# A change to a kernel

A Trainium2 kernel in Tile. Each change is traced through the code before it is run; then its result is given, and at the end why.

## The inputs

The reference program's inputs, by name, type and shape:

~~~text
x: float32 [32, 128, 512]
ctx_2048: float32 [32, 128, 512]
mask_Bx1xSxS2_ff0: float32 [32, 1, 128, 128]
L0_xattn_Wq: float32 [512, 512]
L0_xattn_bq: float32 [512]
L0_xattn_Wk: float32 [512, 128]
L0_xattn_bk: float32 [128]
L0_xattn_Wv: float32 [512, 128]
L0_xattn_bv: float32 [128]
L0_xattn_Wo: float32 [512, 512]
L0_xattn_bo: float32 [512]
L0_xattn_gamma: float32 [512]
L0_xattn_beta: float32 [512]
L1_xattn_ln1_w: float32 [512]
L1_xattn_ln1_b: float32 [512]
L1_xattn_ln2_w: float32 [512]
L1_xattn_ln2_b: float32 [512]
L1_xattn_maa_x: float32 [512]
L1_xattn_maa_w1: float32 [512, 160]
L1_xattn_maa_w2: float32 [5, 32, 512]
L1_xattn_maa_stack: float32 [5, 512]
L1_xattn_time_decay: float32 [512]
L1_xattn_decay_w1: float32 [512, 64]
L1_xattn_decay_w2: float32 [64, 512]
L1_xattn_faaaa: float32 [32, 16]
L1_xattn_Wr: float32 [512, 512]
L1_xattn_Wk: float32 [512, 512]
L1_xattn_Wv: float32 [512, 512]
L1_xattn_Wg: float32 [512, 512]
L1_xattn_Wo: float32 [512, 512]
L1_xattn_gn_w: float32 [512]
L1_xattn_gn_b: float32 [512]
L1_xattn_ffn_maa_k: float32 [512]
L1_xattn_ffn_maa_r: float32 [512]
L1_xattn_ffn_Wk: float32 [512, 512]
L1_xattn_ffn_Wr: float32 [512, 512]
L1_xattn_ffn_Wv: float32 [512, 512]
~~~

## The kernel

This version passes the check below. Parts that the changes do not touch are left out, as marked.

~~~python
from contextlib import ExitStack
from functools import partial
import concourse.bass as bass
import concourse.tile as tile
from concourse import mybir
from concourse._compat import with_exitstack
F32 = mybir.dt.float32
AF = mybir.ActivationFunctionType
ALU = mybir.AluOpType
AX = mybir.AxisListType
PSUM = bass.MemoryType.PSUM
P = 128
B = 32
T = 128
E = 512
KC = E // P
G = 2
N = G * T
NG = B // G
S = 16
HC = P // S
# ... lines 22 to 24 left out
SWITCH = 0.17
WHEN = {}
def place(name):
    parts = name.split("_")
    at = next((i for i in range(1, len(parts)) if parts[i].isdigit()), None)
    if at is None or at == len(parts) - 1 and parts[0] == "pprev":
        return 0, parts[0]
    return int(parts[at]), " ".join(parts[:at] + parts[at + 1 :])
class Cell:
    def __init__(self, tag, shape, name, t=None):
        self.tag, self.shape, self.name, self.t = tag, shape, name, t
        self.group, self.key = place(name) if tag else (0, None)
        self.uses = []
    def __call__(self):
        return self.t
class Step:
    def __init__(self, eng, work, fn, due, mode):
        self.eng, self.work, self.fn, self.due, self.mode = eng, work, fn, due, mode
        self.before, self.behind, self.fresh = set(), [], []
# ... lines 44 to 49 stand in the diff
        self.pools, self.steps, self.begun, self.turns = {}, [], {}, True
    def tag(self, name, bufs, space=None):
        kw = {} if space is None else {"space": space}
        pool = self.ctx.enter_context(self.tc.tile_pool(name=name, bufs=bufs, **kw))
        self.pools[name] = (pool, bufs, [])
    def cell(self, tag, shape, name):
        return Cell(tag, shape, name)
    def add(self, eng, work, fn, r=(), w=(), due=0.0, mode="full", of=None, move=0.0):
        s = Step(eng, work, fn, due, mode)
        names = [c if isinstance(c, tuple) else (c, "") for c in tuple(w) + tuple(r)]
        at = place(of) if of else next((c.group, f"{c.key} {p}".strip()) for c, p in names if c.key)
        s.move = move
        s.group, s.key = at[0], f"{eng} {at[1]}"
        s.due = s.group + WHEN.get(s.key, due - s.group)
        for cells, writes in ((r, False), (w, True)):
            for c in cells:
                c, part = c if isinstance(c, tuple) else (c, None)
                if writes and c.t is None and c not in s.fresh:
                    s.fresh.append(c)
                for p0, w0, s0 in c.uses:
                    if (writes or w0) and s0 is not s and s0.end is None and (p0 is None or part is None or p0 == part):
                        s.before.add(s0)
                c.uses.append((part, writes, s))
        for s0 in s.before:
            s0.behind.append(s)
        self.steps.append(s)
        return s
    def _places(self, s):
        at, gone, taken = 0.0, [], {}
# ... lines 79 to 85 stand in the diff
            pool, bufs, live = self.pools[c.tag]
            taken[c.tag] = taken.get(c.tag, 0) + 1
            if len(live) + taken[c.tag] <= bufs:
                continue
            best = None
            for o in live:
# ... lines 92 to 97 left out
            at = max(at, best[0] + 0.1)
            gone.append(best[1])
        return at, gone
    def _turns(self):
# ... lines 102 to 105 left out
        for s in self.steps:
            for c in s.fresh:
                by_tag.setdefault(c.tag, {}).setdefault(c, []).append(s.due)
        self.begun = {tag: 0 for tag in by_tag}
        for cells in by_tag.values():
            for i, c in enumerate(sorted(cells, key=lambda c: min(cells[c]))):
                c.turn = i
    def give_out(self):
        self.turns and self._turns()
# ... lines 115 to 117 left out
        for s in self.steps:
            if not s.before:
                ready[s.eng].append(s)
        todo, mode, wire = len(self.steps), "full", 0.0
        line, first = sorted([s for s in self.steps if s.eng != "SP"], key=lambda s: s.due), 0
        while todo:
# ... lines 124 to 126 left out
            for e, ss in ready.items():
                pick = None
                for s in ss:
                    if s.eng != "SP" and s.due > line[first].due + self.AHEAD:
                        continue
                    at = free[e]
                    for s0 in s.before:
                        at = max(at, s0.end + (0.0 if s0.eng == e else self.AFTER[s0.eng]))
# ... lines 135 to 137 left out
                    at = max(at, room)
# ... lines 139 to 145 left out
            _, at, s = best
            turn = SWITCH if s.eng == "PE" and s.mode != mode else 0.0
            if s.eng == "PE":
                mode = s.mode
            for c in self._places(s)[1]:
                self.pools[c.tag][2].remove(c)
            for c in s.fresh:
                if c.t is None:
                    pool, bufs, live = self.pools[c.tag]
# ... lines 155 to 171 left out
def mm(n, times=1, share=1):
    return times * max(0.00084 * n, 0.1) * 2 / share
def dve(n, per=1.06):
    return 0.14 + per * n / 1000
def act(n):
    return 0.19 + 0.8 * n / 1000
def pool_(n):
    return 0.08 + 2.3 * n / 1000
def flat(t):
    return t.rearrange("p b t -> p (b t)")
def whole(t):
    return t.rearrange("p c b t -> p (c b t)")
def mat(t):
    return t.rearrange("p d h -> p (d h)")
@with_exitstack
def xattn_rwkv_kernel(
# ... lines 188 to 200 left out
    rows: bass.AP,
    cols: bass.AP,
# ... lines 203 to 214 left out
    consts: bass.AP,
    evens: bass.AP,
    out: bass.AP,
):
    nc = tc.nc
    cp = ctx.enter_context(tc.tile_pool(name="cp", bufs=1))
    dram = ctx.enter_context(tc.tile_pool(name="dram", bufs=1, space=bass.MemoryType.DRAM))
    ident = cp.tile([P, P], F32, name="ident")
    col = cp.tile([P, NV, KC], F32, name="col")
    eps = cp.tile([P, 1], F32, name="eps")
    power = cp.tile([P, 1], F32, name="power")
    prevT = cp.tile([P, KC, B, 2], F32, name="prevT")
    nc.sync.dma_start(ident, consts[:, 35, :])
    nc.sync.dma_start(col, cols)
    nc.vector.memset(eps, 1e-5)
    nc.gpsimd.memset(power, -0.5)
    def load_w(w, width, name, pool, eng):
        t = pool.tile([P, KC, width], F32, name=name)
        eng.dma_start(t, w.rearrange("(c p) m -> p c m", p=P))
# ... lines 234 to 240 stand in the diff
        def stats():
            nc.vector.bn_stats(st(), x())
            nc.vector.bn_aggr(mv(), st())
            nc.vector.tensor_scalar_mul(mv()[:, 0:1], mv()[:, 0:1], -1.0)
        def root():
            nc.gpsimd.tensor_scalar_add(sd()[:, 0:1], mv()[:, 1:2], epsv)
            nc.gpsimd.tensor_tensor(sd()[:, 0:1], sd()[:, 0:1], power, ALU.pow)
# ... lines 248 to 285 stand in the diff
        wa = sa.enter_context(tc.tile_pool(name="wa", bufs=1))
        wt = sa.enter_context(tc.tile_pool(name="wt", bufs=3))
        pl = Plan(sa, tc)
# ... lines 289 to 295 stand in the diff
        pl.tag("sc", 1, PSUM)
        pl.tag("po", 1, PSUM)
        pl.tag("g", 3, PSUM)
        wq = load_w(Wq, E, "wq", wa, nc.scalar)
        wk = load_w(Wk, P, "wk", wa, nc.sync)
        wv = load_w(Wv, P, "wv", wa, nc.sync)
        wo = load_w(Wo0, E, "wo", wa, nc.scalar)
        bk_sb = wa.tile([P, 1], F32, name="bk_sb")
        nc.sync.dma_start(bk_sb, bk)
        ev = wa.tile([P, 2], F32, name="ev")
        nc.sync.dma_start(ev, evens)
        bv_bc = wa.tile([P, P], F32, name="bv_bc")
        nc.sync.dma_start(bv_bc, bv.broadcast_to([P, P]))
        row_bc = wa.tile([P, 3, E], F32, name="row_bc")
        for i in range(3):
            nc.sync.dma_start(row_bc[:, i, :], rows[i : i + 1, :].broadcast_to([P, E]))
        prev_sb = wa.tile([2 * B, E], F32, name="prev_sb")
# ... lines 313 to 330 stand in the diff
                "PE",
                0.1,
                lambda c=c, pt=pt: nc.tensor.transpose(
                    pt()[:, : 2 * B], prev_sb[:, c * P : (c + 1) * P], ident[: 2 * B, : 2 * B]
                ),
                w=[pt],
                due=1.5,
            )
            pl.add(
                "DVE",
                0.2,
                lambda c=c, pt=pt: nc.vector.tensor_copy(prevT[:, c].rearrange("p b r -> p (b r)"), pt()[:, : 2 * B]),
                r=[pt],
                due=1.5,
            )
        def attend(gr):
# ... lines 347 to 351 left out
            for b in range(G):
                bb = gr * G + b
                add("SP", 0.7, lambda b=b, bb=bb: nc.sync.dma_start(xs[b](), x[bb]), w=[xs[b]], due=D - 1.0, move=1.5)
                add(
                    "SP",
# ... lines 357 to 359 left out
                    move=2.0,
                    due=D - 1.0,
                )
                add("SP", 0.7, lambda b=b, bb=bb: nc.sync.dma_start(ms[b](), mask[bb]), w=[ms[b]], due=D - 0.9, move=0.5)
            xT = pl.cell("xT", [P, KC, G, T], f"xT_{gr}")
            for b in range(G):
                pt = pl.cell("g", [P, KC, T], f"pxT_{gr}_{b}")
                def turn(b=b, pt=pt):
# ... lines 368 to 450 left out
            for b in range(G):
                po = pl.cell("po", [P, 4, T], f"po_{gr}_{b}")
                sm = pl.cell("sm", [T, 32], f"sm_{gr}_{b}")
                for gp in range(2):
# ... lines 455 to 457 left out
                    def scores(b=b, gp=gp, sc=sc):
                        for g in range(2):
                            for j in range(4):
                                at = slice(32 * j, 32 * j + 32)
                                nc.tensor.matmul(
                                    sc()[:, j, g].rearrange("p e s -> p (e s)"),
                                    qT()[at, 2 * gp + g, b, :],
                                    kT()[at, b].rearrange("p e s -> p (e s)"),
# ... lines 466 to 468 left out
                    add("PE", mm(N, 8, 4), scores, r=[(qT, 2 * gp), (qT, 2 * gp + 1), kT], w=[sc], due=due, mode="rows")
                    pTs = []
                    for jp in range(2):
                        pr = pl.cell("pr", [T, 8, T], f"pr_{n}_{jp}")
                        mx = pl.cell("mx", [T, 8], f"mx_{n}_{jp}")
                        add(
                            "DVE",
                            dve(1024),
                            lambda b=b, sc=sc, jp=jp, pr=pr: nc.vector.tensor_tensor(
                                pr(),
                                sc()[:, 2 * jp : 2 * jp + 2].rearrange("p j g e s -> p (j g e) s"),
                                ms[b]().unsqueeze(1).broadcast_to([T, 8, T]),
# ... lines 481 to 483 left out
                            w=[pr],
                            due=due,
                        )
                        add(
                            "DVE",
                            dve(1024),
                            lambda pr=pr, mx=mx: nc.vector.tensor_reduce(mx(), pr(), AX.X, ALU.max, negate=True),
                            r=[pr],
                            w=[mx],
                            due=due + 0.01,
                        )
                        for i in range(2):
                            j = 2 * jp + i
# ... lines 497 to 524 stand in the diff
                                nc.tensor.matmul(
                                    po()[32 * j : 32 * j + 32, 2 * gp : 2 * gp + 2, :],
                                    v2()[:, b, j, e].rearrange("p f d -> p (f d)"),
                                    pTs[j]()[:, :, e, :],
                                    start=(e == 0),
                                    stop=(e == 1),
                                )
                    add("PE", mm(N, 8, 4), weigh, r=[v2] + pTs, w=[(po, gp)], due=due, mode="cols")
# ... lines 533 to 569 stand in the diff
                add("SP", 0.7, lambda z=z, bb=bb: nc.sync.dma_start(x1d[bb], z()), r=[z], w=[x1c[bb]], due=due, move=1.5)
        for gr in range(NG):
            attend(gr)
        with tc.manual_schedule():
            pl.give_out()
        w1 = load_w(maa_w1, 160, "w1", cp, nc.scalar)
        w2 = cp.tile([P, E], F32, name="w2")
        nc.scalar.dma_start(w2, maa_w2[0:P, :])
        wd1 = load_w(decay_w1, 64, "wd1", cp, nc.scalar)
        wd2 = cp.tile([P, E], F32, name="wd2")
        nc.scalar.dma_start(wd2[0:64], decay_w2)
        for at in (64, 96):
            nc.scalar.dma_start(wd2[at : at + 32], maa_w2[P:160, :])
        wk1 = load_w(WkT, E, "wk1", cp, nc.scalar)
        wr1 = load_w(WrT, E, "wr1", cp, nc.scalar)
        wo1 = cp.tile([P, KC, E], F32, name="wo1")
        for d in range(S):
            nc.scalar.dma_start(
                wo1[d * HC : (d + 1) * HC], WoT.rearrange("(c h d) m -> d h c m", h=HC, d=S)[d]
            )
        wv1 = cp.tile([P, KC, E], F32, name="wv1")
        wg1 = cp.tile([P, KC, E], F32, name="wg1")
        for src, dst, n in ((WvT, wv1, "v"), (WgT, wg1, "g")):
            for half in range(2):
                tmp = wt.tile([P, 2, E], F32, tag="wtmp", name=f"wtmp_{n}{half}")
                nc.scalar.dma_start(
                    tmp, src.rearrange("(c p) m -> p c m", p=P)[:, 2 * half : 2 * half + 2, :]
                )
                for c in range(2):
                    nc.gpsimd.tensor_copy(
                        dst[:, 2 * half + c].rearrange("p (c d h) -> p c d h", d=S, h=HC),
                        tmp[:, c].rearrange("p (c h d) -> p c d h", h=HC, d=S),
                    )
        fv = load_w(fWvT, E, "fv", cp, nc.scalar)
# ... lines 604 to 606 left out
        rows3 = wa.tile([P, 3, P], F32, name="rows3")
        gcol = cp.tile([P, 2, KC], F32, name="gcol")
        for d in range(S):
            at = slice(d * HC, (d + 1) * HC)
            by_d = consts.rearrange("(h d) n m -> d h n m", d=S)[d]
            nc.scalar.dma_start(rows3[at], by_d[:, 32:35, :])
            nc.scalar.dma_start(
                gcol[at], cols.rearrange("(h d) v c -> d h v c", d=S)[d][:, GNW : GNB + 1, :]
            )
        same_t = wa.tile([P, P], F32, name="same")
        nc.scalar.dma_start(same_t, consts[:, 33, :])
        heads8 = same_t.rearrange("p (h d) -> p h d", d=S)[:, :, 0]
        give = cp.tile([P, 4, 4, HC], F32, name="give")
        nc.vector.memset(give, 0.0)
        for dd in range(4):
            nc.vector.tensor_copy(give[:, dd, dd, :], heads8)
        share = cp.tile([P, KC, S, HC], F32, name="share")
        for c in range(KC):
            nc.vector.tensor_scalar_mul(
                share[:, c], heads8.unsqueeze(1).broadcast_to([P, S, HC]), col[:, U, c : c + 1]
# ... lines 627 to 643 stand in the diff
    pl.tag("g", 3, PSUM)
    add, cell = pl.add, pl.cell
    kx, vx, vd = [], [], []
    for i in range(2):
        t = fix.tile([P, KC, G, T], F32, name=f"kx{i}")
        kx.append(Cell(None, None, f"kx{i}", t=t))
        t = fix.tile([P, KC, 1 + N], F32, name=f"vx{i}")
        nc.gpsimd.memset(t, 0.0)
        vx.append(Cell(None, None, f"vx{i}", t=t))
        vd.append([])
# ... lines 654 to 663 stand in the diff
        nc.vector.memset(t[:, 2 * i : 2 * i + 2], 0.0)
    w4 = Cell(None, None, "w4", t=t)
    def shift(zs, gr, which, wcol, bcol, row, due):
        xn = cell("xn", [P, KC, G, T + 1], f"xn{which}_{gr}")
        sx = cell("sx", [P, KC, G, T], f"sx{which}_{gr}")
        add(
            "ACT",
            0.2,
            lambda: nc.scalar.copy(xn()[:, :, :, 0], prevT[:, :, gr * G : (gr + 1) * G, row]),
            r=zs,
# ... lines 674 to 676 left out
        for c2 in range(0, KC, 2):
            pt = cell("g", [P, 2, G, T], f"pxn{which}_{gr}_{c2}")
            def turn(c2=c2, pt=pt):
                for i in range(2):
                    for b in range(G):
                        nc.tensor.transpose(pt()[:, i, b], zs[b]()[:, (c2 + i) * P : (c2 + i + 1) * P], ident)
            add("PE", 0.43, turn, r=zs, w=[pt], due=due, mode="turn")
            for i in range(2):
                c = c2 + i
                add(
                    "ACT",
                    0.56,
                    lambda c=c, i=i, pt=pt: nc.scalar.activation(
                        xn()[:, c, :, 1:], pt()[:, i], AF.Identity, bias=col[:, bcol, c : c + 1], scale=col[:, wcol, c : c + 1]
                    ),
                    r=[pt],
# ... lines 693 to 695 left out
        for c in range(0, KC, 2):
            add(
                "POOL",
# ... lines 699 to 738 left out
    def project(w, src, m0, m, name, due, to=0):
        pp = cell("g", [P, E], name)
# ... lines 741 to 748 left out
        pp = cell("g", [P, 2, N], name)
# ... lines 750 to 761 left out
    def by_token(src, b, w, name, due):
        pp = cell("g", [P, E], name)
        for c2 in range(0, KC, 2):
            def go(c2=c2):
                for c in (c2, c2 + 1):
                    nc.tensor.matmul(
                        pp(),
                        src()[:, c, b, :],
                        (w() if isinstance(w, Cell) else w)[:, c, :],
# ... lines 771 to 773 left out
            add("PE", mm(E, 2), go, r=[(src, c2), (src, c2 + 1)] + weights(w), w=[pp], due=due)
# ... lines 775 to 777 left out
    def rows_of(gr, which):
        xs = [cell("x" + which, [T, E], f"x1{which}_{gr}_{b}") for b in range(G)]
        for b in range(G):
            bb = gr * G + b
            add("SP", 0.7, lambda b=b, bb=bb: nc.sync.dma_start(xs[b](), x1d[bb]), r=[x1c[bb]], w=[xs[b]], due=gr - 2.0, move=1.5)
        return xs
    def load1(gr):
        g = Group()
        g.gr = gr
        g.xt = rows_of(gr, "t")
        g.st = cell("s0", [P, G, KC, S], f"s0_{gr}")
        for b in range(G):
            bb = gr * G + b
            add(
                "SP",
                0.7,
                lambda b=b, bb=bb: nc.sync.dma_start(
                    g.st()[:, b],
                    s0[bb].rearrange("r e -> (r e)").rearrange("(c p d) -> p c d", c=KC, d=S),
                ),
                w=[(g.st, b)],
                move=2.0,
                due=gr - 1.5,
            )
        return g
    def front(g):
        gr = g.gr
# ... lines 805 to 821 stand in the diff
        hd = cell("hd", [P, N], f"hd_{gr}")
        pp0 = project(w1, xx, 0, P, f"ph0_{gr}", D + 0.15)
        add("ACT", act(N), lambda: nc.scalar.activation(h0(), pp0()[:, :N], AF.Tanh), r=[pp0], w=[h0], due=D + 0.15)
        def x5s(ids, due):
            ts = {i: cell("x5", [P, KC, G, T], f"x5_{gr}_{i}") for i in ids}
            for c2 in range(0, KC, 2):
                if ids[0] < 4:
                    pps = {i: cell("g", [P, 2, N], f"px5_{gr}_{i}_{c2}") for i in ids}
                    at = {(i, c2 + c): (pps[i], c, 32 * i) for i in ids for c in range(2)}
                elif c2 == 0:
                    pps = {c: cell("g", [P, 2, N], f"px5_{gr}_4_{c}") for c in range(2)}
                    at = {(4, c): (pps[c % 2], c // 2, 64 + 32 * (c % 2)) for c in range(KC)}
                wi, hi = (w2, h0) if ids[0] < 4 else (wd2, hd)
                def go(at=at, wi=wi, hi=hi):
                    for (i, c), (pp, half, lo) in sorted(at.items(), key=lambda a: a[0][1]):
# ... lines 837 to 843 left out
                if ids[0] < 4 or c2 == 0:
                    add("PE", mm(N, len(at) // 2), go, r=[hi], w=list(pps.values()), due=due, mode="rows")
                for i in ids:
                    for c in range(c2, c2 + 2):
                        pp, half, _ = at[i, c]
                        add(
                            "DVE",
                            0.48,
                            lambda i=i, c=c, pp=pp, half=half: nc.vector.scalar_tensor_tensor(
                                flat(ts[i]()[:, c]),
# ... lines 854 to 857 left out
                                ALU.mult,
# ... lines 859 to 863 left out
                    add(
                        "POOL",
                        pool_(512),
                        lambda i=i, c2=c2: nc.gpsimd.tensor_add(
                            ts[i]()[:, c2 : c2 + 2].rearrange("p c b t -> p (c b) t"),
                            ts[i]()[:, c2 : c2 + 2].rearrange("p c b t -> p (c b) t"),
                            xn()[:, c2 : c2 + 2, :, 1:].rearrange("p c b t -> p (c b) t"),
                        ),
                        r=[(xn, c2), (xn, c2 + 1)],
                        w=[(ts[i], c2), (ts[i], c2 + 1)],
# ... lines 874 to 876 left out
        def heads(src, w, dst, off, tag, due):
            for c in range(0, KC, 2):
                pp = project2(w, src, c, f"p{tag}_{gr}_{c}", due)
                add(
                    "ACT",
                    act(512),
                    lambda c=c, pp=pp: nc.scalar.copy(
                        (dst()[:, c : c + 2, off:] if off else dst()[:, c : c + 2].rearrange("p c b t -> p c (b t)")), pp()
                    ),
                    r=[pp],
                    w=[(dst, c), (dst, c + 1)],
                    due=due,
                )
        xw, xk = x5s((1, 0), D + 0.25)
# ... lines 891 to 907 stand in the diff
        heads(xv, wv1, g.v, 1, "v", D + 0.6)
        g.vd = vd[gr % 2]
        for c in range(KC):
            def store(c=c):
                for j in range(4):
# ... lines 913 to 915 left out
            add("SP", 2.6, store, r=[(g.v, c)], w=[g.vd[c]], of=f"vd_{gr}_{c}", due=D + 0.6, move=1.0)
        g.r = cell("r", [P, KC, G, T], f"r_{gr}")
        g.rk = [cell("rk", [P, 2, G, T], f"rk_{gr}_{i}") for i in range(2)]
        for c in range(0, KC, 2):
            pp = project2(wr1, xr, c, f"pr_{gr}_{c}", D + 0.7)
            add(
                "ACT",
                act(512),
                lambda c=c, pp=pp: nc.scalar.copy(whole(g.r()[:, c : c + 2]), pp().rearrange("p c n -> p (c n)")),
# ... lines 925 to 928 left out
            add(
                "DVE",
                dve(512),
                lambda c=c, pp=pp: nc.vector.tensor_tensor(
# ... lines 933 to 935 left out
                    ALU.mult,
# ... lines 937 to 942 left out
        g.gt = cell("gt", [P, KC, G, T], f"gt_{gr}")
        for c in range(0, KC, 2):
            pp = project2(wg1, xg, c, f"pg_{gr}_{c}", D + 0.85)
            both = [(g.gt, c), (g.gt, c + 1)]
            add(
                "ACT",
                act(512),
                lambda c=c, pp=pp: nc.scalar.activation(
                    whole(g.gt()[:, c : c + 2]), pp().rearrange("p c n -> p (c n)"), AF.Tanh, scale=0.5
                ),
                r=[pp],
                w=both,
                due=D + 0.85,
            )
            def gates(c=c, pp=pp):
                gc = whole(g.gt()[:, c : c + 2])
                nc.vector.scalar_tensor_tensor(gc, gc, 1.0, pp().rearrange("p c n -> p (c n)"), ALU.add, ALU.mult)
            add("DVE", dve(512), gates, r=[pp], w=both, due=D + 0.85)
        g.ew = cell("ew", [P, KC, G, T], f"ew_{gr}")
        for c2 in range(0, KC, 2):
            pp = cell("g", [P, 2, N], f"pew_{gr}_{c2}")
            def decays(c2=c2, pp=pp):
                for i in range(2):
                    nc.tensor.matmul(
                        pp()[:, i], wd2[0:64, (c2 + i) * P : (c2 + i + 1) * P], hd()[0:64], start=True, stop=True
                    )
            add("PE", mm(N, 2), decays, r=[hd], w=[pp], due=D + 0.95, mode="rows")
            for i in range(2):
                c = c2 + i
                add(
                    "ACT",
                    0.48,
                    lambda c=c, i=i, pp=pp: nc.scalar.activation(
                        flat(g.ew()[:, c]), pp()[:, i], AF.Exp, bias=col[:, TD, c : c + 1]
                    ),
                    r=[pp],
                    w=[(g.ew, c)],
                    due=D + 0.95,
                )
# ... lines 982 to 988 stand in the diff
            k, v, r = g.k, g.v, g.r
            add(
                "ACT",
                act(1016),
                lambda c=c: nc.scalar.activation(
                    w4()[:, :, :, 1:T],
                    g.ew()[:, c, :, 0 : T - 1].unsqueeze(1).broadcast_to([P, 4, G, T - 1]),
# ... lines 996 to 1000 left out
                of=f"w4_{n}",
# ... lines 1002 to 1005 left out
            add(
                "PE",
                mm(N),
                lambda c=c, pd=pd: nc.tensor.matmul(pd()[:, :N], mat(share[:, c]), flat(g.rk[c // 2]()[:, c % 2]), start=True, stop=True),
# ... lines 1010 to 1013 left out
            add(
                "DVE",
                dve(N),
                lambda c=c, own=own, pd=pd: nc.vector.tensor_tensor(
                    own(), pd()[:, :N].rearrange("p (b t) -> p b t", b=G), v()[:, c, 1:].rearrange("p (b t) -> p b t", b=G), ALU.mult
# ... lines 1019 to 1025 left out
            for dd in range(4):
                due = D + 0.06 * dd
                q, e = dd // 2, dd % 2
                if e == 0:
                    kv = cell("kv", [P, 2, 4, G, T], f"kv_{n}_{q}")
# ... lines 1031 to 1064 left out
                ar = cell("ar", [P, 4, N], f"ar_{n}_{dd}")
                tiles.append(ar)
                add(
                    "DVE",
                    2.3,
                    lambda kv=kv, a=a, e=e: nc.vector.tensor_tensor_scan(
                        a().rearrange("p j b t -> p (j b t)"),
                        w4().rearrange("p j b t -> p (j b t)"),
                        kv()[:, e].rearrange("p j b t -> p (j b t)"),
                        0.0,
                        ALU.mult,
                        ALU.add,
                    ),
                    r=[(kv, e), w4],
# ... lines 1079 to 1081 left out
                add(
                    "DVE",
                    dve(1024),
                    lambda c=c, a=a, ar=ar: nc.vector.tensor_tensor(
                        ar(),
                        a().rearrange("p j b t -> p j (b t)"),
                        flat(r()[:, c]).unsqueeze(1).broadcast_to([P, 4, N]),
                        ALU.mult,
                    ),
                    r=[a, (r, c)],
                    w=[ar],
# ... lines 1093 to 1096 left out
                def read_out(d0=dd - 1, tiles=tiles, acc=acc):
                    for d in (d0, d0 + 1):
                        for j in range(4):
                            nc.tensor.matmul(
                                acc()[32 * j : 32 * j + 32, :N],
                                give[:, d].rearrange("p e h -> p (e h)"),
                                tiles[d]()[:, j],
                                start=(d == 0),
# ... lines 1105 to 1111 stand in the diff
                dve(N),
                lambda acc=acc, own=own: nc.vector.tensor_add(flat(own()), acc()[:, :N], flat(own())),
                r=[acc],
                w=[own],
                of=f"raw_{n}",
                due=due,
            )
            add(
                "PE",
                mm(N),
                lambda pc=pc, own=own: nc.tensor.matmul(pc()[:, :N], mat(centre), flat(own()), start=True, stop=True),
                r=[own],
                w=[pc],
                due=due,
            )
            add(
                "ACT",
                act(N),
                lambda c=c, pc=pc: nc.scalar.activation(
                    flat(g.att()[:, c]), pc()[:, :N], AF.Copy, scale=gcol[:, 0, c : c + 1]
                ),
                r=[pc],
# ... lines 1134 to 1140 stand in the diff
        g.rstd = cell("rstd", [P, N], f"rstd_{gr}")
# ... lines 1142 to 1211 stand in the diff
        kk = cell("x5", [P, KC, G, T], f"kk_{gr}")
        fk, fr = [cell("wf", [P, KC, E], f"{n}_{gr}") for n in ("fk", "fr")]
        for f, src in ((fk, fWkT), (fr, fWrT)):
            add(
                "SP",
                0.7,
                lambda f=f, src=src: nc.sync.dma_start(f(), src.rearrange("(c p) m -> p c m", p=P)),
                w=[f],
                move=6.0,
                due=D + 0.5,
            )
        for c in range(0, KC, 2):
            pp = project2(fk, xk, c, f"pkk_{gr}_{c}", D + 0.5)
            both = [(kk, c), (kk, c + 1)]
            add(
                "ACT",
                act(512),
                lambda c=c, pp=pp: nc.scalar.activation(
                    whole(kk()[:, c : c + 2]), pp().rearrange("p c n -> p (c n)"), AF.Relu
                ),
                r=[pp],
                w=both,
                due=D + 0.5,
            )
            add(
                "ACT",
                act(512),
                lambda c=c: nc.scalar.activation(whole(kk()[:, c : c + 2]), whole(kk()[:, c : c + 2]), AF.Square),
                w=both,
                due=D + 0.5,
            )
        for b in range(G):
# ... lines 1244 to 1246 left out
            pr = by_token(xr, b, fr, f"prr_{gr}_{b}", due)
# ... lines 1248 to 1257 left out
            add("POOL", pool_(512), lambda b=b, rr=rr: nc.gpsimd.tensor_add(rr(), rr(), g.x1[b]()), r=[g.x1[b]], w=[rr], due=due)
# ... lines 1259 to 1261 left out
    for gr in range(NG):
# ... lines 1263 to 1268 left out
def _constants(np):
    head = np.kron(np.eye(P // S), np.ones((S, S)))
    at = np.arange(P) % S
# ... lines 1272 to 1281 left out
def kernel(**inputs):
# ... lines 1283 to 1294 left out
    consts, evens = _constants(np)
# ... lines 1296 to 1326 left out
    for name, a in arrays.items():
        a = np.ascontiguousarray(a)
        sent[f"in_{name}_dram"] = a
        args.append(
            nc.dram_tensor(f"in_{name}_dram", a.shape, mybir.dt.from_np(a.dtype), kind="ExternalInput").ap()
        )
    args.append(nc.dram_tensor("out_0_dram", (B, T, E), F32, kind="ExternalOutput").ap())
# ... lines 1334 to 1337 left out
~~~

## The check

Each version is built for the chip and then run in the instruction-level simulator with its race detector on. The run must end, and the outputs must be finite and agree with the reference within bounds. A version can fail by a data race, a semaphore race, a deadlock, NaN or inf, wrong values, a read of memory that it has not written, or a refusal by the build. The simulator fills memory that was never written with NaN and refuses most reads of bytes that still belong to an earlier tile. Tile gives a tile its slot at its first write; tiles of one tag take their slots in the order in which the code first writes them, while other ready work may be reordered; a deadlock over slots is found when the kernel is built.

## Change 1, to the kernel above

~~~diff
--- before.py
+++ after.py
@@ -44,6 +44,7 @@
         self.end = None
 class Plan:
     AHEAD = 0.6
+    FREE = ("g",)
     AFTER = {"PE": 0.25, "DVE": 0.1, "ACT": 0.15, "POOL": 0.12, "SP": 0.0}
     def __init__(self, ctx, tc):
         self.ctx, self.tc = ctx, tc
@@ -79,7 +80,7 @@
         fresh = [c for c in s.fresh if c.t is None]
         for c in fresh:
             taken[c.tag] = taken.get(c.tag, 0) + 1
-        if self.turns and any(c.turn - self.begun[c.tag] >= taken[c.tag] for c in fresh):
+        if self.turns and any(c.tag not in self.FREE and c.turn - self.begun[c.tag] >= taken[c.tag] for c in fresh):
             return None, gone
         taken = {}
         for c in fresh:
@@ -234,7 +235,7 @@
         return t
     x1d = [dram.tile([T, E], F32, name=f"x1d_{b}") for b in range(B)]
     x1c = [Cell(None, None, f"x1d_{b}", t=x1d[b]) for b in range(B)]
-    def norm(pl, x, z, name, epsv, due):
+    def norm(pl, x, z, name, epsv, due, pool=False):
         st = pl.cell("ln_st", [P, nc.vector.BN_STATS_DIM], f"st_{name}")
         mv = pl.cell("ln_mv", [P, nc.vector.BN_AGGR_DIM], f"mv_{name}")
         sd = pl.cell("ln_sd", [P, 2], f"sd_{name}")
@@ -248,38 +249,22 @@
             nc.gpsimd.tensor_tensor(sd()[:, 1:2], mv()[:, 0:1], sd()[:, 0:1], ALU.mult)
         pl.add("DVE", dve(512) + 0.35, stats, r=[x], w=[st, mv], due=due)
         pl.add("POOL", 1.0, root, r=[mv], w=[sd], due=due)
-        pl.add(
-            "POOL",
-            pool_(512),
-            lambda: nc.gpsimd.tensor_scalar(z(), x(), sd()[:, 0:1], sd()[:, 1:2], ALU.mult, ALU.add),
-            r=[x, sd],
-            w=[z],
-            due=due,
-        )
-    def sum_norm(pl, x, z, sm, name, epsv, due):
-        mv = pl.cell("ln_mv", [P, 2], f"mv_{name}")
-        sd = pl.cell("ln_sd", [P, 2], f"sd_{name}")
-        pl.add("POOL", 0.25, lambda: nc.gpsimd.tensor_scalar_mul(mv()[:, 0:1], sm(), -1.0 / E), r=[sm], w=[(mv, 0)], due=due)
+        if pool:
+            pl.add(
+                "POOL",
+                pool_(512),
+                lambda: nc.gpsimd.tensor_scalar(z(), x(), sd()[:, 0:1], sd()[:, 1:2], ALU.mult, ALU.add),
+                r=[x, sd],
+                w=[z],
+                due=due,
+            )
+            return
         pl.add(
             "ACT",
-            0.8,
-            lambda: nc.scalar.activation(z(), x(), AF.Square, bias=mv()[:, 0:1], accum_out=mv()[:, 1:2]),
-            r=[x, (mv, 0)],
-            w=[z, (mv, 1)],
-            due=due,
-        )
-        def root():
-            nc.gpsimd.tensor_scalar(sd()[:, 0:1], mv()[:, 1:2], 1.0 / E, epsv, ALU.mult, ALU.add)
-            nc.gpsimd.tensor_tensor(sd()[:, 0:1], sd()[:, 0:1], power, ALU.pow)
-            nc.gpsimd.tensor_tensor(sd()[:, 1:2], mv()[:, 0:1], sd()[:, 0:1], ALU.mult)
-        pl.add("POOL", 1.0, root, r=[(mv, 0), (mv, 1)], w=[sd], due=due)
-        pl.add(
-            "ACT",
-            0.82,
+            act(512),
             lambda: nc.scalar.activation(z(), x(), AF.Identity, bias=sd()[:, 1:2], scale=sd()[:, 0:1]),
             r=[x, sd],
             w=[z],
-            of=f"zz_{name}",
             due=due,
         )
     with ExitStack() as sa:
@@ -289,7 +274,7 @@
         pl.turns = False
         for tag, bufs in (("x", 6), ("z", 2), ("ct", 2), ("m", 4), ("xT", 2), ("qT", 2), ("kT", 2), ("pr", 3)):
             pl.tag(tag, bufs)
-        for tag, bufs in (("pT", 4), ("oT", 2), ("bc", 2), ("mx", 6), ("sm", 2), ("rs", 2), ("rT", 2)):
+        for tag, bufs in (("pT", 4), ("oT", 3), ("bc", 2), ("mx", 6), ("sm", 2), ("rs", 2), ("rT", 2)):
             pl.tag(tag, bufs)
         for tag in ("ln_st", "ln_mv", "ln_sd"):
             pl.tag(tag, 2)
@@ -313,18 +298,15 @@
         nc.sync.dma_start(prev_sb, prev)
         bq4 = wa.tile([P, KC], F32, name="bq4")
         nc.vector.tensor_scalar_mul(bq4, col[:, BQ], 0.25)
-        sel = wa.tile([32, 4, P], F32, name="sel")
-        nc.vector.memset(sel, 0.0)
-        firsts = consts.rearrange("(k d) n m -> d k n m", d=S)[0]
-        for g in range(4):
-            for j in range(4):
-                at = 8 * j + 2 * g
-                nc.scalar.dma_start(sel[at : at + 2, g, :], firsts[2 * j : 2 * j + 2, 33, :])
         v2s = []
         for i in range(2):
             t = wa.tile([T, G, 4, 2, 2, S], F32, name=f"v2_{i}")
             nc.gpsimd.memset(t, 0.0)
             v2s.append(Cell(None, None, f"v2_{i}", t=t))
+        rds = []
+        for i in range(4):
+            t = dram.tile([4, 8, T], F32, name=f"rd_{i}")
+            rds.append(Cell(None, None, f"rd_{i}", t=t))
         for c in range(KC):
             pt = pl.cell("g", [P, E], f"pprev_{c}")
             pl.add(
@@ -497,28 +479,25 @@
                             pT = pl.cell("pT", [T, 2, 2, T], f"pT_{n}_{j}")
                             pt = pl.cell("g", [T, 4, T], f"ppT_{n}_{j}")
                             pTs.append(pT)
-                            def exps(i=i, pr=pr, mx=mx, h0=8 * j + 4 * gp, sm=sm):
+                            def exps(i=i, pr=pr, mx=mx, h0=16 * gp + 2 * j, sm=sm):
                                 for h in range(4):
                                     nc.scalar.activation(
                                         pr()[:, 4 * i + h, :],
                                         pr()[:, 4 * i + h, :],
                                         AF.Exp,
                                         bias=mx()[:, 4 * i + h : 4 * i + h + 1],
-                                        accum_out=sm()[:, h0 + h : h0 + h + 1],
+                                        accum_out=sm()[:, h0 + 8 * (h // 2) + h % 2 :][:, 0:1],
                                     )
-                            add("ACT", 2.3, exps, r=[mx], w=[(pr, i), (sm, 2 * j + gp)], due=due)
+                            add("ACT", 1.75, exps, r=[mx], w=[(pr, i), (sm, 2 * j + gp)], due=due)
                             def turn(i=i, pr=pr, pt=pt):
                                 for h in range(4):
                                     nc.tensor.transpose(pt()[:, h, :], pr()[:, 4 * i + h, :], ident)
                             add("PE", 0.43, turn, r=[(pr, i)], w=[pt], due=due, mode="turn")
-                            add(
-                                "DVE",
-                                dve(512),
-                                lambda pt=pt, pT=pT: nc.vector.tensor_copy(pT().rearrange("p g e t -> p (g e) t"), pt()),
-                                r=[pt],
-                                w=[pT],
-                                due=due,
-                            )
+                            dst = lambda pT=pT: pT().rearrange("p g e t -> p (g e) t")
+                            if j == 0:
+                                add("ACT", act(512), lambda pt=pt, dst=dst: nc.scalar.copy(dst(), pt()), r=[pt], w=[pT], due=due)
+                            else:
+                                add("DVE", dve(512), lambda pt=pt, dst=dst: nc.vector.tensor_copy(dst(), pt()), r=[pt], w=[pT], due=due)
                     def weigh(b=b, gp=gp, pTs=pTs, po=po):
                         for e in range(2):
                             for j in range(4):
@@ -533,37 +512,32 @@
                 due = D + 0.5 * b + 0.45
                 n = f"{gr}_{b}"
                 rs = pl.cell("rs", [T, 32], f"rs_{n}")
-                rT = pl.cell("rT", [32, T], f"rT_{n}")
-                pt = pl.cell("g", [P, E], f"prT_{n}")
-                pb = pl.cell("g", [P, 4, T], f"pb_{n}")
+                rT = pl.cell("rT", [T, 32], f"rT_{n}")
                 bc = pl.cell("bc", [P, 4, T], f"bc_{n}")
                 oT = pl.cell("oT", [P, 4, T], f"oT_{n}")
                 pw = pl.cell("g", [P, E], f"pw_{n}")
                 xb = xs[b]
                 z = pl.cell("z", [T, E], f"z_{n}")
                 add("DVE", 0.3, lambda rs=rs, sm=sm: nc.vector.reciprocal(rs(), sm()), r=[sm], w=[rs], due=due)
-                add("PE", 0.2, lambda pt=pt, rs=rs: nc.tensor.transpose(pt()[:32, :T], rs(), ident), r=[rs], w=[pt], due=due, mode="turn")
-                add("DVE", dve(T), lambda pt=pt, rT=rT: nc.vector.tensor_copy(rT(), pt()[:32, :T]), r=[pt], w=[rT], due=due)
-                def broad(pb=pb, rT=rT):
-                    for g in range(4):
-                        nc.tensor.matmul(pb()[:, g], sel[:, g, :], rT(), start=True, stop=True)
-                add("PE", mm(T, 4), broad, r=[rT], w=[pb], due=due)
-                add("ACT", act(512), lambda pb=pb, bc=bc: nc.scalar.copy(bc(), pb()), r=[pb], w=[bc], due=due)
-                add(
-                    "DVE",
-                    dve(512),
-                    lambda oT=oT, po=po, bc=bc: nc.vector.tensor_tensor(oT(), po(), bc(), ALU.mult),
-                    r=[po, bc],
-                    w=[oT],
-                    due=due,
-                )
+                add("DVE", 0.25, lambda rT=rT, rs=rs: nc.vector.transpose(rT(), rs()), r=[rs], w=[rT], due=due)
+                rd = rds[2 * (gr % 2) + b]
+                def away(rd=rd, rT=rT):
+                    for i in range(4):
+                        nc.sync.dma_start(rd()[:, :, 32 * i : 32 * i + 32].rearrange("g k q -> (g k) q"), rT()[32 * i : 32 * i + 32])
+                add("SP", 1.8, away, r=[rT], w=[rd], of=f"rd_{n}", due=due, move=0.3)
+                def spread(rd=rd, bc=bc):
+                    for k in range(8):
+                        nc.sync.dma_start(bc()[S * k : S * k + S], rd()[:, k].unsqueeze(0).broadcast_to([S, 4, T]))
+                add("SP", 3.6, spread, r=[rd], w=[bc], due=due, move=1.5)
+                add("ACT", act(512), lambda oT=oT, po=po: nc.scalar.copy(oT(), po()), r=[po], w=[oT], due=due)
+                add("POOL", pool_(512), lambda oT=oT, bc=bc: nc.gpsimd.tensor_mul(oT(), oT(), bc()), r=[bc], w=[oT], due=due)
                 for g2 in range(0, 4, 2):
                     def proj(g2=g2, pw=pw, oT=oT):
                         for g in (g2, g2 + 1):
                             nc.tensor.matmul(pw(), oT()[:, g, :], wo[:, g, :], start=(g == 0), stop=(g == 3))
                     add("PE", mm(E, 2), proj, r=[oT], w=[pw], due=due)
                 add("DVE", dve(512), lambda pw=pw, xb=xb: nc.vector.tensor_add(xb(), pw(), xb()), r=[pw], w=[xb], due=due)
-                norm(pl, xb, z, f"a_{n}", 1e-6, due)
+                norm(pl, xb, z, f"a_{n}", 1e-6, due, pool=True)
                 add("POOL", pool_(512), lambda z=z: nc.gpsimd.tensor_mul(z(), z(), row_bc[:, 1, :]), w=[z], due=due)
                 add("POOL", pool_(512), lambda z=z: nc.gpsimd.tensor_add(z(), z(), row_bc[:, 2, :]), w=[z], due=due)
                 bb = gr * G + b
@@ -627,17 +601,24 @@
             )
         centre = cp.tile([P, S, HC], F32, name="centre")
         nc.vector.tensor_copy(centre, rows3[:, 0].rearrange("p (h d) -> p d h", d=S))
-        mean = cp.tile([P, 4, HC], F32, name="mean")
-        nc.vector.tensor_copy(
-            mean, rows3[:, 2].rearrange("p (h d) -> p h d", d=S)[:, :, 0].unsqueeze(1).broadcast_to([P, 4, HC])
-        )
+        mean = cp.tile([P, 32], F32, name="mean")
+        nc.vector.memset(mean, 0.0)
+        nc.vector.tensor_copy(mean[:, 0:HC], rows3[:, 2].rearrange("p (h d) -> p h d", d=S)[:, :, 0])
+        back_n = wa.tile([P, P], F32, name="back_n")
+        nc.vector.memset(back_n, 0.0)
+        for c in range(KC):
+            nc.scalar.dma_start(
+                back_n[32 * c : 32 * c + HC], consts.rearrange("(h d) n m -> d h n m", d=S)[0][:, 33, :]
+            )
+        back = cp.tile([P, S, HC], F32, name="back")
+        nc.vector.tensor_copy(back, back_n.rearrange("p (h d) -> p d h", d=S))
     pl = Plan(ctx, tc)
     fix = ctx.enter_context(tc.tile_pool(name="fix", bufs=1))
     for tag, bufs in (("xt", 2), ("xc", 2), ("s0", 3), ("z", 3), ("xn", 2), ("sx", 2), ("x5", 4), ("h0", 1), ("hd", 1)):
         pl.tag(tag, bufs)
     for tag, bufs in (("ew", 1), ("r", 2), ("gt", 2), ("att", 1), ("rstd", 1), ("rk", 3), ("own", 2)):
         pl.tag(tag, bufs)
-    for tag, bufs in (("sq", 1), ("wf", 1), ("kv", 3), ("ar", 3), ("ln_sm", 3), ("ln_mv", 3), ("ln_sd", 3)):
+    for tag, bufs in (("sq", 4), ("wf", 1), ("kv", 3), ("ar", 3), ("ln_st", 2), ("ln_mv", 2), ("ln_sd", 2)):
         pl.tag(tag, bufs)
     pl.tag("a", 1, PSUM)
     pl.tag("acc", 1, PSUM)
@@ -654,10 +635,6 @@
         for c in range(KC):
             t = dram.tile([HC, 4, 4, N], F32, name=f"vd{i}_{c}")
             vd[i].append(Cell(None, None, f"vd{i}_{c}", t=t))
-    rds = []
-    for i in range(2):
-        t = dram.tile([KC, 32, N], F32, name=f"rd1_{i}")
-        rds.append(Cell(None, None, f"rd1_{i}", t=t))
     wp = ctx.enter_context(tc.tile_pool(name="wp", bufs=1, space=PSUM))
     t = wp.tile([P, 4, G, T], F32, name="w4")
     for i in range(2):
@@ -805,17 +782,7 @@
         D = gr - 1.0
         zs = [cell("z", [T, E], f"zt_{gr}_{b}") for b in range(G)]
         for b in range(G):
-            sm = cell("ln_sm", [P, 1], f"smt_{gr}_{b}")
-            add(
-                "ACT",
-                0.8,
-                lambda b=b, sm=sm: nc.scalar.activation(zs[b](), g.xt[b](), AF.Copy, accum_out=sm()),
-                r=[g.xt[b]],
-                w=[zs[b], sm],
-                of=f"smt_{gr}_{b}",
-                due=D,
-            )
-            sum_norm(pl, g.xt[b], zs[b], sm, f"t_{gr}_{b}", 1e-5, D)
+            norm(pl, g.xt[b], zs[b], f"t_{gr}_{b}", 1e-5, D)
         xn, sx = shift(zs, gr, "t", LN1W, LN1B, 1, D + 0.05)
         xx = mixed(xn, sx, MAAX, "x5", f"xx_{gr}", D + 0.1)
         h0 = cell("h0", [P, N], f"h0_{gr}")
@@ -891,17 +858,20 @@
         pdd = cell("g", [P, E], f"pdd_{gr}")
         def hidden():
             for c in range(KC):
-                for i, w, src in (
-                    (0, wd1[:, c, 0:32], xw),
-                    (1, wd1[:, c, 32:64], xw),
-                    (2, w1[:, c, P:160], xx),
-                    (3, w1[:, c, P:160], xx),
-                ):
+                for i, w, src in ((0, wd1[:, c, 0:32], xw), (1, wd1[:, c, 32:64], xw), (2, w1[:, c, P:160], xx)):
                     nc.tensor.matmul(
                         pdd()[32 * i : 32 * i + 32, :N], w, flat(src()[:, c]), start=(c == 0), stop=(c == KC - 1)
                     )
         add("PE", mm(N, 4), hidden, r=[xw, xx], w=[pdd], due=D + 0.35, mode="cols")
-        add("ACT", act(N), lambda: nc.scalar.activation(hd(), pdd()[:, :N], AF.Tanh), r=[pdd], w=[hd], due=D + 0.35)
+        for at, of in ((slice(0, 96), slice(0, 96)), (slice(96, P), slice(64, 96))):
+            add(
+                "ACT",
+                act(N),
+                lambda at=at, of=of: nc.scalar.activation(hd()[at], pdd()[of, :N], AF.Tanh),
+                r=[pdd],
+                w=[(hd, at.start)],
+                due=D + 0.35,
+            )
         g.k, g.v = kx[gr % 2], vx[gr % 2]
         heads(xk, wk1, g.k, 0, "k", D + 0.4)
         xv, xr = x5s((2, 3), D + 0.5)
@@ -982,7 +952,7 @@
     def recurrence(g):
         gr = g.gr
         g.att = cell("att", [P, KC, G, T], f"att_{gr}")
-        g.sq = cell("sq", [P, KC, N], f"sq_{gr}")
+        g.sq = []
         for c in range(KC):
             D = gr + 0.25 * c
             n = f"{gr}_{c}"
@@ -1105,7 +1075,9 @@
                                 stop=(d == 3),
                             )
                 add("PE", mm(N, 8, 4), read_out, r=tiles[dd - 1 :], w=[acc], due=due, mode="cols")
+            sq = cell("sq", [P, N], f"sq_{n}")
             pc = cell("g", [P, E], f"pc_{n}")
+            g.sq.append(sq)
             due = D + 0.25
             add(
                 "DVE",
@@ -1134,7 +1106,7 @@
                 w=[(g.att, c)],
                 due=due,
             )
-            add("ACT", act(N), lambda c=c, pc=pc: nc.scalar.activation(g.sq()[:, c], pc()[:, :N], AF.Square), r=[pc], w=[(g.sq, c)], due=due)
+            add("ACT", act(N), lambda sq=sq, pc=pc: nc.scalar.activation(sq(), pc()[:, :N], AF.Square), r=[pc], w=[sq], due=due)
     def tail(g):
         gr = g.gr
         D = gr + 1.0
@@ -1142,70 +1114,53 @@
         pvar = cell("g", [P, E], f"pvar_{gr}")
         def variances():
             for c in range(KC):
-                nc.tensor.matmul(pvar()[32 * c : 32 * c + 32, :N], mat(mean), g.sq()[:, c], start=True, stop=True)
-        add("PE", mm(N, 2), variances, r=[g.sq], w=[pvar], due=D, mode="cols")
+                nc.tensor.matmul(pvar()[32 * c : 32 * c + 32, :N], mean, g.sq[c](), start=True, stop=True)
+        add("PE", mm(N, 2), variances, r=g.sq, w=[pvar], due=D, mode="cols")
         add(
             "ACT", 3.0, lambda: nc.scalar.activation(g.rstd(), pvar()[:, :N], AF.Sqrt, bias=eps), r=[pvar], w=[g.rstd], due=D
         )
         add("DVE", 1.7, lambda: nc.vector.reciprocal(g.rstd(), g.rstd()), w=[g.rstd], due=D)
-        bc = cell("sq", [P, KC, N], f"bc_{gr}")
-        rd = rds[gr % 2]
-        add("SP", 0.7, lambda: nc.sync.dma_start(rd().rearrange("c r n -> (c r) n"), g.rstd()), r=[g.rstd], w=[rd], of=f"rd_{gr}", due=D, move=0.7)
-        def spread():
-            for i in range(4):
-                nc.sync.dma_start(bc()[32 * i : 32 * i + 32], rd().rearrange("c r n -> r c n"))
-        add("SP", 1.8, spread, r=[rd], w=[bc], due=D + 0.02, move=3.0)
-        for c in range(0, KC, 2):
-            both = [(g.att, c), (g.att, c + 1)]
-            add(
-                "POOL",
-                pool_(512),
-                lambda c=c: nc.gpsimd.tensor_mul(
-                    whole(g.att()[:, c : c + 2]), whole(g.att()[:, c : c + 2]), bc()[:, c : c + 2].rearrange("p c n -> p (c n)")
-                ),
-                r=[bc],
-                w=both,
-                of=f"gm_{gr}_{c}",
-                due=D + 0.05,
-            )
+        for c2 in range(0, KC, 2):
+            pbs = [cell("g", [P, E], f"pb_{gr}_{c2 + i}") for i in range(2)]
+            def broad(c2=c2, pbs=pbs):
+                for i in range(2):
+                    at = slice(32 * (c2 + i), 32 * (c2 + i) + 32)
+                    nc.tensor.matmul(pbs[i]()[:, :N], mat(back)[at], g.rstd()[at], start=True, stop=True)
+            add("PE", mm(N, 2, 2), broad, r=[g.rstd], w=pbs, due=D + 0.05, mode="rows")
             for i in range(2):
+                c = c2 + i
                 add(
-                    "ACT",
+                    "DVE",
+                    dve(N),
+                    lambda c=c, pb=pbs[i]: nc.vector.tensor_mul(pb()[:, :N], pb()[:, :N], flat(g.att()[:, c])),
+                    r=[(g.att, c)],
+                    w=[pbs[i]],
+                    due=D + 0.05,
+                )
+                add(
+                    "DVE",
                     0.48,
-                    lambda c=c + i: nc.scalar.activation(
-                        flat(g.att()[:, c]), flat(g.att()[:, c]), AF.Identity, bias=gcol[:, 1, c : c + 1]
+                    lambda c=c, pb=pbs[i]: nc.vector.scalar_tensor_tensor(
+                        flat(g.gt()[:, c]), pb()[:, :N], gcol[:, 1, c : c + 1], flat(g.gt()[:, c]), ALU.add, ALU.mult
                     ),
-                    w=[both[i]],
-                    of=f"ga_{gr}_{c + i}",
+                    r=[pbs[i]],
+                    w=[(g.gt, c)],
+                    of=f"gn_{gr}_{c}",
                     due=D + 0.05,
                 )
-            add(
-                "POOL",
-                pool_(512),
-                lambda c=c: nc.gpsimd.tensor_mul(
-                    whole(g.gt()[:, c : c + 2]), whole(g.gt()[:, c : c + 2]), whole(g.att()[:, c : c + 2])
-                ),
-                r=both,
-                w=[(g.gt, c), (g.gt, c + 1)],
-                of=f"gn_{gr}_{c}",
-                due=D + 0.05,
-            )
         g.x1 = rows_of(gr, "c")
         zs = [cell("z", [T, E], f"zc_{gr}_{b}") for b in range(G)]
         for b in range(G):
             pp = by_token(g.gt, b, wo1, f"pwo_{gr}_{b}", D + 0.15 + 0.05 * b)
-            sm = cell("ln_sm", [P, 1], f"smc_{gr}_{b}")
             add(
                 "DVE",
                 dve(512),
-                lambda b=b, pp=pp, sm=sm: nc.vector.scalar_tensor_tensor(
-                    g.x1[b](), pp(), 1.0, g.x1[b](), ALU.mult, ALU.add, accum_out=sm()
-                ),
+                lambda b=b, pp=pp: nc.vector.tensor_add(g.x1[b](), pp(), g.x1[b]()),
                 r=[pp],
-                w=[g.x1[b], sm],
+                w=[g.x1[b]],
                 due=D + 0.2 + 0.05 * b,
             )
-            sum_norm(pl, g.x1[b], zs[b], sm, f"c_{gr}_{b}", 1e-5, D + 0.2 + 0.05 * b)
+            norm(pl, g.x1[b], zs[b], f"c_{gr}_{b}", 1e-5, D + 0.2 + 0.05 * b)
         xn, sx = shift(zs, gr, "c", LN2W, LN2B, 0, D + 0.35)
         xk = mixed(xn, sx, FMK, "x5", f"yk_{gr}", D + 0.4)
         xr = mixed(xn, sx, FMR, "x5", f"yr_{gr}", D + 0.45)
~~~

### Trace

1. Hunks in the diff's order.
 - `FREE = ("g",)`, and `_places`: tag `g` (3 PSUM slots) no longer waits its turn.
 - `norm` gains `pool`; `sum_norm` is removed. The last normalize step runs on ACT unless `pool=True`.
 - `oT` goes from 2 to 3 slots.
 - `sel` is removed; four DRAM cells `rds` of [4, 8, T] are added.
 - `exps` uses a new `sm` column order; the `pT` copy runs on ACT for `j == 0`.
 - `rT` becomes [T, 32] through a DVE transpose; `away` and `spread` are DMAs through DRAM; `oT` is an ACT copy plus a POOL multiply.
 - `mean` is [P, 32] padded; `back_n` and `back` are new.
 - `sq` becomes four [P, N] tiles; `ln_sm` goes, `ln_st` comes; the second-phase `rds` is removed.
 - `front` uses `norm`; `hidden` has three column tiles, with two Tanh steps into `hd`.
 - `tail` uses `broad` on PE plus two DVE steps per chunk; the residual add has no accumulator.

2. `sm` columns. `h0=16 * gp + 2 * j`, and head h writes column `h0 + 8 * (h // 2) + h % 2`. For gp=0, j=0: 0, 1, 8, 9. For gp=0, j=3: 6, 7, 14, 15. For gp=1, j=3: 22, 23, 30, 31. In general the column is 8·(2gp+g)+(2j+e), so all 32 are written once. Part keys `2 * j + gp` are distinct over 0..7, and `reciprocal` reads the whole `sm`, so it follows all eight steps. No column stays NaN.

3. Transpose and bounce. DVE transposes 32×32 blocks independently. `rs` is [128, 32], so block i gives rT[32i+c, q] = rs[32i+q, c]. `away` sends rows 32i..32i+31 to `rd()[:, :, 32 * i : 32 * i + 32]` viewed as `(g k) q`. The g step 8·128 equals eight k steps of 128, so the merge is legal, and row c lands at g=c//8, k=c%8. For i=0, c=9 the target is g=1, k=1; for i=3, c=31 it is g=3, k=7, t=96..127. The order agrees with step 2. The Trainium skill lists the DVE transpose as SBUF to SBUF, with both dims multiples of 32; 128 and 32 qualify.

4. `spread` writes `bc()[S * k : S * k + S]` for k=0..7, partitions 0–15 up to 112–127, each from [4, T] broadcast to [16, 4, T]. `weigh` puts (j, e) at partition 32j+16e, so k=2j+e is p//16. The removed `sel` mapped the same heads, so the factor is the correct one. Only the source repeats; every destination element is named once.

5. Is the DRAM bounce ordered? DMAs on one queue do not order a write before a read. The plan puts `spread` behind `away` by `r=[rd]`, and `rd` is a `dram.tile`, so Tile tracks the accesses and inserts the completion wait. Reuse: `rds[2 * (gr % 2) + b]` has indices 0..3; gr=2 rewrites index 0 after gr=0's reads, a WAR on the same tile. `rd` and `bc` are wholly covered by 4 and 8 DMAs.

6. `oT`: ACT copies PSUM `po` to SBUF, then POOL multiplies two SBUF operands, so POOL never sees PSUM. `proj` has `r=[oT]`, with both writes before it. `dst=dst` and `pt=pt` bind the closures per loop trip.

7. `norm` on ACT computes Identity with scale `sd()[:, 0:1]` = (var+eps)^-0.5 and bias -mean times that. `stats` negates the mean after `bn_aggr`; the population variance matches the former sum/E. `ln_st`, `ln_mv` and `ln_sd` are all declared in both plans. No surviving call uses `sum_norm` or `ln_sm` in the printed lines.

8. `hidden`: i=0..2 write `pdd` partitions 0–95; 96–127 remain unwritten. The reads are `pdd()[0:96]` into `hd[0:96]`, then `pdd()[64:96]` into `hd[96:128]`. Each starts on a quadrant. `x5s` uses `64 + 32 * (c % 2)`, both holding tanh of the same hidden rows. `r=[hd]` has no part, so it waits for both parts. No unwritten PSUM is read.

9. Variances. HC=8. `mean` is zeroed, and columns 0..7 take the head averages. Output rows 32c+8..32c+31 are 0, and with `bias=eps` the root is positive, so the reciprocal is finite. `back_n` is zeroed and rows 32c..32c+7 take consts rows 16h of plane 33, the head indicator. `back[32c+h, d, h2]` reads column 16·h2+d, which is 1 only when h=h2. Output partition 8d+h2 therefore gets rstd row 32c+h2. This is the `(d h)` order of `mat(share)` and `mat(centre)`. Zero rows times finite values give zero.

10. `broad`: for c2=0 the row tiles are 0 and 32, for c2=2 they are 64 and 96. The Trainium skill says different row tiles may not write one bank together; the outputs are two live cells `pbs[0]` and `pbs[1]`, each [P, E] fp32 = 2048 bytes = one bank. Different banks, each with `start=True`.

11. DVE: `tensor_mul(pb, pb, att)` has one PSUM and one SBUF input and an fp32 PSUM output; then (pb+bias)·gt, again one PSUM input. The algebra is the removed att·bc, plus bias, times gt. `by_token(g.gt, ...)` reads parts c, c+1 written by the `gn` steps.

12. `sq`: four slots of 1024 bytes replace one of 4096. The c=3 square precedes `variances`, which has `r=g.sq`, and no fifth tile is needed by that group. The next group's first `sq` (due gr+1.25) waits behind `variances` (due gr+1.0).

13. Space. In the first phase `oT` adds 2048 bytes and `sel` returns 2048; `back_n` and `back` add 512 each, and `rT` gives back 768 over two slots. That is about +256 bytes before padding, with no total to form. The second phase carries `back` but fewer small tiles.

14. Can `FREE` jam the plan? Suppose both `by_token(g.gt, b)` first halves hold `g` slots after gn 0 and 1. The second halves need gn 2 and 3, hence `broad` c2=2, which takes two slots; only one would remain. Test: `broad` c2=2 needs only `rstd`, is ready along with c2=0, and has due D+0.05 against D+0.15. It can be placed when two slots free up, at or before the time gn 0 and 1 finish, unless other `g` users keep filling them. The pick rule at lines 139 to 145 is left out, so this stays possible but undemonstrated.

15. Weighing. Every data path traced gives the former values, with operands legal and ordered. The riskiest new access is `spread` reading `rd` after `away`, closed by the tracked `dram.tile` together with `r=[rd]`. The residual risk is the slot jam of step 14, which would stop the build. The forecast is a pass.

Verdict before the run: it passes the check (chance of passing: 72 in 100).

### Result

The version passed the check.

## Why change 1 passed

A near version failed with a data race:

~~~text
PsumBankConflict: PSUM bank conflict (core 0): PE WRITE(pb_0_0_8294) and the earlier PE WRITE(pb_0_0_8294) both use PSUM bank 4, partitions 0-31, and nothing orders them: the earlier instruction is PE instruction #3080 and engine PE is only synchronized with PE instructions through #3071. PSUM collision: two Tensor Engine matmuls from different row tiles (stationary operands at SBUF partitions 0 and 64, tiling mode 32x128) write the same PSUM bank quadrant (partitions 0-127 and 0-127) without ordering. The PE array runs different row tiles of one tiling mode concurrently; on trn2 this is NRT error 1004 (PSUM_COLLISION) at 4 or more fp32 columns per matmul and silently wrong sums at 1-2 colum [cut]
~~~

From that version to this one:

~~~diff
--- before.py
+++ after.py
@@ -1121,31 +1121,32 @@
         )
         add("DVE", 1.7, lambda: nc.vector.reciprocal(g.rstd(), g.rstd()), w=[g.rstd], due=D)
-        pbs = [cell("g", [P, 2, N], f"pb_{gr}_{i}") for i in range(2)]
-        def broad():
-            for c in range(KC):
-                at = slice(32 * c, 32 * c + 32)
-                nc.tensor.matmul(pbs[c % 2]()[:, c // 2], mat(back)[at], g.rstd()[at], start=True, stop=True)
-        add("PE", mm(N, 1, 0.8), broad, r=[g.rstd], w=pbs, due=D + 0.05, mode="rows")
-        for c in range(KC):
-            add(
-                "DVE",
-                dve(N),
-                lambda c=c: nc.vector.tensor_mul(pbs[c % 2]()[:, c // 2], pbs[c % 2]()[:, c // 2], flat(g.att()[:, c])),
-                r=[(g.att, c)],
-                w=[(pbs[c % 2], c // 2)],
-                of=f"pb_{gr}_{c}",
-                due=D + 0.05,
-            )
-            add(
-                "DVE",
-                0.48,
-                lambda c=c: nc.vector.scalar_tensor_tensor(
-                    flat(g.gt()[:, c]), pbs[c % 2]()[:, c // 2], gcol[:, 1, c : c + 1], flat(g.gt()[:, c]), ALU.add, ALU.mult
-                ),
-                r=[(pbs[c % 2], c // 2)],
-                w=[(g.gt, c)],
-                of=f"gn_{gr}_{c}",
-                due=D + 0.05,
-            )
+        for c2 in range(0, KC, 2):
+            pbs = [cell("g", [P, E], f"pb_{gr}_{c2 + i}") for i in range(2)]
+            def broad(c2=c2, pbs=pbs):
+                for i in range(2):
+                    at = slice(32 * (c2 + i), 32 * (c2 + i) + 32)
+                    nc.tensor.matmul(pbs[i]()[:, :N], mat(back)[at], g.rstd()[at], start=True, stop=True)
+            add("PE", mm(N, 2, 2), broad, r=[g.rstd], w=pbs, due=D + 0.05, mode="rows")
+            for i in range(2):
+                c = c2 + i
+                add(
+                    "DVE",
+                    dve(N),
+                    lambda c=c, pb=pbs[i]: nc.vector.tensor_mul(pb()[:, :N], pb()[:, :N], flat(g.att()[:, c])),
+                    r=[(g.att, c)],
+                    w=[pbs[i]],
+                    due=D + 0.05,
+                )
+                add(
+                    "DVE",
+                    0.48,
+                    lambda c=c, pb=pbs[i]: nc.vector.scalar_tensor_tensor(
+                        flat(g.gt()[:, c]), pb()[:, :N], gcol[:, 1, c : c + 1], flat(g.gt()[:, c]), ALU.add, ALU.mult
+                    ),
+                    r=[pbs[i]],
+                    w=[(g.gt, c)],
+                    of=f"gn_{gr}_{c}",
+                    due=D + 0.05,
+                )
         g.x1 = rows_of(gr, "c")
         zs = [cell("z", [T, E], f"zc_{gr}_{b}") for b in range(G)]
~~~

The place most easily broken is the `broad` step in `tail`. It multiplies four 32-row slices of `mat(back)`, whose stationary operands start at partitions 0, 32, 64 and 96, so they are four row tiles.

The near version used `pbs[c % 2]()[:, c // 2]`. Chunks c=0 and c=2 therefore both wrote `pbs[0]`, at disjoint columns of one bank, from row tiles 0 and 64. The message names `pb_0_0_8294` on both sides and partitions 0 and 64, which fits that pair. PE was synchronized only through #3071, so nothing ordered the write after #3080.

The rule comes from the PSUM page and the message: different row tiles may not write one bank quadrant concurrently, and disjoint columns do not help.

This version makes a separate `cell("g", [P, E], ...)` for each chunk. A row is 512 × 4 = 2048 bytes, one whole bank. Each matmul writes `pbs[i]()[:, :N]` of its own tile, so within a trip tiles 0 and 32, then 64 and 96, hit different banks. When the c2=2 trip takes over a slot, the DVE steps with `r=[pbs[i]]` and `w=[pbs[i]]` stand between the old matmul and the new one, and the slot's release waits for them.

On a chip. No chip run of this version is shown, and a pass in the simulator leaves that open.

The trace in hindsight. The forecast was right. Step 10 decided it: it quotes the row-tile rule and finds one bank per cell. It checks only the two cells of one trip; the slot handoff between trips is closed by the DVE readers, which it did not say. Step 15 names `spread` as the riskiest access, though the near run shows that the banks of `broad` were the tighter risk. The pass settles step 14: no slot deadlock arose at build with `FREE = ("g",)` under this plan. Steps 4 and 9 rested partly on left-out lines for `v2` and the constants, and step 14 on the left-out pick rule; the value check supports the first two.

To carry over. When a change issues matmuls whose stationary operands start at different partitions (row tiles), list the PSUM bank that each one writes. Two row tiles of one tiling mode with nothing ordering them need separate banks or separate bank quadrants, even if their columns are disjoint.
